# A change to a kernel

A Trainium2 kernel in raw Bass. Each change is traced through the code before it is run; then its result is given, and at the end why.

## The inputs

From the reference program:

~~~python
kernel_name = 'mk_adaln_d1_jaxref_r4_8d4f0b'
~~~

The reference program's inputs, by name, type and shape:

~~~text
L0_attn_x: float32 [8, 512, 256]
L0_attn_Wq: float32 [256, 256]
L0_attn_bq: float32 [256]
L0_attn_Wk: float32 [256, 256]
L0_attn_bk: float32 [256]
L0_attn_Wv: float32 [256, 256]
L0_attn_bv: float32 [256]
L0_attn_Wo: float32 [256, 256]
L0_attn_bo: float32 [256]
L0_ffn_weight: float32 [256, 256]
L0_ffn_bias: float32 [256]
L0_c: float32 [8, 256]
L0_wmod: float32 [256, 1536]
~~~

## The kernel

This version passes the check below.

~~~python
from contextlib import ExitStack
import concourse.bass as bass
from concourse import mybir
ALU = mybir.AluOpType
ACT = mybir.ActivationFunctionType
F32 = mybir.dt.float32
F32R = mybir.dt.float32r
F8 = mybir.dt.float8e4
I32 = mybir.dt.int32
AX_X = mybir.AxisListType.X
P = 128
HEADS = 16
LN_EPS = 1e-5
BLOCK = 32
FP6_MAX = 7.5
MX_EPS = 1e-30
TO_E4M3 = 64.0
TIE_DOWN = -(2.0 ** -21) / TO_E4M3
def adaln_block(nc, x, wq, bq, wk, bk, wv, bv, wo, bo, wf, bf, cond, wmod, out):
    B, L, D = x.shape
    NT = L // P
    NC = D // P
    DH = D // HEADS
    HC = HEADS // NC
    INV_SCALE = 1.0 / float(DH) ** 0.5
    NB = D // BLOCK
    MODS = wmod.shape[1] // D
    assert P % DH == 0 and L == 512 and D == 256
    OFFS = [0]
    while 2 * max(OFFS[-1], 1) < L or OFFS[-1] == 0:
        OFFS.append(max(1, 2 * OFFS[-1]))
    NO = len(OFFS)
    assert NO == 10
    SLOT = [2 * (n % 4) + n // 4 for n in range(8)] + [8, 10]
    NS = 11
    REST = NS
    SLOTS = NS + 1
    SCOL = 192
    CHUNKS = SLOTS // 4
    QK_POOL = [3, 6, 7, 9]
    QK_DVE = [n for n in range(NO) if n not in QK_POOL]
    V_EARLY = 4
    V_AT, HT_AT, XDT_AT, FFN_AT, SUM_AT, QKP_AT = [0, 0, 0, 1], 1, 6, [8, 8, 9, 9], [2, 3, 4], [5, 5, 10]
    QK_AT = {0: [4], 1: [5], 2: [8]}
    QUANT_AT, DEQUANT_AT, RESULT_AT = 3, 4, 9
    PV_POOL = [0, 2, 4, 6, 8]
    PV_DVE = [n for n in range(NO) if n not in PV_POOL]
    ORDER = [0, 1, REST] + list(range(2, NO))
    SETS = [[0, 1, 2, 3], [4, 5, 6, 7], [8, 9]]
    GABO, GA, GB, GBBF, CB, SB = range(6)
    NROWS, NATT = 6, 2
    rows_dram = nc.dram_tensor("mod_rows", [B, NROWS, D], F32, kind="Internal")
    cols_dram = nc.dram_tensor("mod_cols", [B, P, 2 * NC], F32, kind="Internal")
    with ExitStack() as ctx:
        def sb(name, shape, dt=F32):
            return ctx.enter_context(nc.sbuf_tensor(name, shape, dt))
        def sem(name):
            return ctx.enter_context(nc.semaphore(name))
        ps01, ps23, ps45, ps67 = (ctx.enter_context(nc.psum_tensor(f"ps{i}", [P, 2, 512], F32)) for i in range(4))
        ident = sb("ident", [P, P])
        sel_sum = sb("sel_sum", [P, 2, NC, 32])
        sel_bc = sb("sel_bc", [P, 4, NC, P], F32R)
        tie = sb("tie", [P, 1])
        minus_half = sb("minus_half", [P, NT])
        w_raw = sb("w_raw", [P, 5, NC, D])
        wT = sb("wT", [P, 5, NC, D])
        bias_rows = sb("bias_rows", [3 * NC, P])
        bias_cols = sb("bias_cols", [P, 3 * NC])
        wf_amax = sb("wf_amax", [P, NC * NB])
        wf_scale = sb("wf_scale", [P, NC * NB])
        wf_inv = sb("wf_inv", [P, NC * NB])
        wf_q = sb("wf_q", [P, NC * D], F8)
        cond_sb = sb("cond_sb", [B, D])
        cond_e = sb("cond_e", [B, D])
        cond_r = sb("cond_r", [B, D])
        silu = sb("silu", [B, D])
        siluT = sb("siluT", [P, NC, B])
        pv_sums = sb("pv_sums", [P, 3, NC, L])
        acc, acc_pool, pv_dve = (pv_sums[:, i] for i in range(3))
        wmod_sb = pv_sums[:, :, :, :].rearrange("p a c l -> p (a c l)").rearrange("p (k n) -> p k n", k=NC)
        pv_pool = sb("pv_pool", [P, 2, NC, L])
        mod = pv_pool[0:B, :, :, :].rearrange("p a c l -> p (a c l)")[:, 0:MODS * D].rearrange("b (m n) -> b m n", n=D)
        brow = sb("brow", [B, 2, D])
        sgn = sb("sgn", [B, 2, D])
        mag = sb("mag", [B, 2, D])
        rows8 = sb("rows8", [B, NROWS, D])
        cols8 = sb("cols8", [P, B, 2 * NC])
        rows_att = sb("rows_att", [P, NATT, D])
        rows_ffn = sb("rows_ffn", [P, NROWS - NATT, D])
        cols = sb("cols", [P, 2 * NC])
        x_in = sb("x_in", [P, NT, D])
        x_norm = sb("x_norm", [P, NT, D])
        hT = sb("hT", [P, NC, L])
        qT = sb("qT", [P, NC, L])
        kT = sb("kT", [P, NC, L])
        v_next = sb("v_next", [P, NC, L])
        sel_bc_f = v_next[:, :, :].rearrange("p c (s q) -> p c s q", q=P).rearrange("p c s q -> p (c s) q") \
            .rearrange("p (s c) q -> p s c q", c=NC)
        vT = sb("vT", [P, NC, L])
        v_sum_next = sb("v_sum_next", [P, NC])
        v_sum = sb("v_sum", [P, NC])
        sum1, negmean1, sq1, var1, rstd1, shift1 = (sb(nm, [P, NT]) for nm in
                                                    ("sum1", "negmean1", "sq1", "var1", "rstd1", "shift1"))
        stats2 = sb("stats2", [P, NT, 6])
        mean2, diff2, var2, negmean2, rstd2, shift2 = (sb(nm, [P, NT]) for nm in
                                                       ("mean2", "diff2", "var2", "negmean2", "rstd2", "shift2"))
        prod = sb("prod", [P, NO, NC, L])
        s_sb = sb("s_sb", [P, L])
        s2_sb = sb("s2_sb", [64, L])
        mx = sb("mx", [P, NT, HEADS])
        mx0 = sb("mx0", [P, NT, HEADS])
        em = sb("em", [P, NT, HEADS])
        d = sb("d", [P, NT, NS, HEADS])
        e = sb("e", [P, NT, NS, HEADS])
        w = sb("w", [P, NT, SLOTS, HEADS])
        z_sum = sb("z_sum", [P, NT, HEADS])
        z_all = sb("z_all", [P, NT, HEADS])
        z_inv = sb("z_inv", [P, NT, HEADS])
        w_split = sb("w_split", [P, NT, SLOTS, 2, HEADS], F32R)
        w_rows = sb("w_rows", [P, CHUNKS, L], F32R)
        wo_g = sb("wo_g", [P, NC, D])
        wf_g = sb("wf_g", [P, NC, D])
        x_res = sb("x_res", [P, NT, D])
        x_res_b = sb("x_res_b", [P, NT, D])
        x1 = sb("x1", [P, NT, D])
        x1_b = sb("x1_b", [P, NT, D])
        x1_norm = sb("x1_norm", [P, NT, D])
        h2 = sb("h2", [P, NT, D])
        amax = sb("amax", [P, NT * NB])
        mx_scale = sb("mx_scale", [P, NT * NB])
        mx_inv = sb("mx_inv", [P, NT * NB])
        zq = sb("zq", [P, NT * D])
        q8 = sb("q8", [P, NT * D], F8)
        xd = zq[:, :].rearrange("p (t c) -> p t c", c=D)
        xdT = sb("xdT", [P, NC, L])
        outb = sb("outb", [P, NT, D])
        s_small = sem("small_loaded")
        s_brow = sem("bias_rows_loaded")
        s_w_in = [sem(f"{nm}_loaded") for nm in ("wq", "wk", "wv", "wo", "wf")]
        s_wmod = [sem(f"wmod_{nm}_loaded") for nm in ("columns", "rows")]
        s_spill = sem("modulation_spilled")
        s_const = sem("constants_made")
        s_cset = sem("setup_dve_step")
        s_aset = sem("setup_act_step")
        s_pset = sem("setup_pe_step")
        s_selbc = sem("sel_bc_made")
        s_wTe = sem("weights_transposed")
        s_xin = sem("x_in_loaded")
        s_cols = sem("cols_loaded")
        s_rowsa = sem("attention_rows_loaded")
        s_rowsf = sem("ffn_rows_loaded")
        s_xres = sem("x_res_loaded")
        s_out = sem("out_stored")
        s_ln1 = sem("layer_norm1_act_step")
        s_var1 = sem("layer_norm1_variance_ready")
        s_rs1 = sem("layer_norm1_pool_step")
        s_ln2 = sem("layer_norm2_dve_step")
        s_var2 = sem("layer_norm2_variance_ready")
        s_rs2 = sem("layer_norm2_pool_step")
        s_xnorm = sem("x_norm_ready")
        s_hTp = sem("hT_in_psum")
        s_hT = sem("hT_ready")
        s_qkp = sem("qk_in_psum")
        s_qk = sem("qk_ready")
        s_vp = sem("v_in_psum")
        s_vn = sem("next_v_ready")
        s_v = sem("v_ready")
        s_prod = sem("prod_dve_ready")
        s_prodp = sem("prod_pool_ready")
        s_sp = sem("scores_in_psum")
        s_s = sem("scores_ready")
        s_T = sem("scores_by_token")
        s_sm = sem("softmax_dve_step")
        s_max = sem("max_ready")
        s_em = sem("exp_of_max_ready")
        s_d = sem("scores_less_max")
        s_e = sem("exps_ready")
        s_w = sem("weights_normalised")
        s_hi = sem("weights_high_part")
        s_lo = sem("weights_split")
        s_wrp = sem("weight_rows_in_psum")
        s_wr = sem("weight_rows_ready")
        s_bc = sem("weights_broadcast")
        s_acc0 = sem("acc_started")
        s_pv = sem("pv_product_done")
        s_pvadd = sem("pv_dve_step")
        s_pvpool = sem("pv_pool_added")
        s_o = sem("attention_out_ready")
        s_wog = sem("wo_gated")
        s_wfg = sem("wf_gated")
        s_xrb = sem("x_res_biased")
        s_yp = sem("y_in_psum")
        s_x1 = sem("x1_ready")
        s_x1b = sem("x1_biased")
        s_post = sem("post_dve_step")
        s_x1n = sem("x1_norm_ready")
        s_mod = sem("x1_norm_scaled")
        s_h2 = sem("h2_ready")
        s_z = sem("zq_ready")
        s_q8 = sem("q8_ready")
        s_xd = sem("xd_ready")
        s_xdTp = sem("xdT_in_psum")
        s_xdT = sem("xdT_ready")
        s_ffp = sem("ffn_in_psum")
        s_outb = sem("out_ready")
        CONST_SUM = 5 + 4 * NC
        CONST_BC = CONST_SUM + 3
        CONST_ALL = CONST_BC + NO - 1
        SETUP_COLS, SETUP_MOD, SETUP_WF, SETUP_ROWS = 6, 7, 13, 20
        NLN1, NRS1, NLN2, NRS2 = 3, 2, 3, 2
        NPOST = 3
        NSM = 5
        TILE = [(t // 2, (t % 2) * D) for t in range(NT)]
        QK_N, QP_N, PV_N = len(QK_DVE), len(QK_POOL), NO
        PP_N, PD_N = len(PV_POOL), len(PV_DVE)
        def by_token(ps):
            return ps[:, :, :].rearrange("p k (t c) -> p (k t) c", c=D)
        def over(small, n):
            return small.unsqueeze(2).broadcast_to([small.shape[0], small.shape[1], n])
        def iterations(eng, step):
            step(-2, True, False, False, False)
            step(-1, True, True, False, False)
            step(0, True, True, True, False)
            step(1, True, True, True, True)
            with eng.Fori(2, B - 2) as b:
                step(b, True, True, True, True)
            step(B - 2, False, True, True, True)
            step(B - 1, False, False, True, True)
            step(B, False, False, False, True)
        def first(b):
            return isinstance(b, int) and b == 0
        def b_is(b, value):
            return isinstance(b, int) and b == value
        block = ctx.enter_context(nc.Block())
        @block.sync
        def _(sp):
            sp.dma_start(cond_sb[:, :], cond).then_inc(s_small, 16)
            for i, v in enumerate((bq, bk, bv)):
                sp.dma_start(bias_rows[NC * i:NC * i + NC, :], v.rearrange("(c p) -> c p", p=P)).then_inc(s_small, 16)
            wmod_v = wmod.rearrange("(k p) n -> p k n", p=P)
            n_cols = 2 * D
            sp.dma_start(wmod_sb[:, :, 0:n_cols], wmod_v[:, :, 0:n_cols]).then_inc(s_wmod[0], 16)
            sp.dma_start(x_in[:, :, :], x[0].rearrange("(t p) c -> p t c", p=P)).then_inc(s_xin, 16)
            def weight(i):
                v = (wq, wk, wv, wo, wf)[i]
                sp.dma_start(w_raw[:, i, :, :], v.rearrange("(c p) k -> p c k", p=P)).then_inc(s_w_in[i], 16)
            for i in range(3):
                weight(i)
            sp.dma_start(wmod_sb[:, :, n_cols:], wmod_v[:, :, n_cols:]).then_inc(s_wmod[1], 16)
            weight(3)
            weight(4)
            sp.dma_start(brow[:, 0, :], bo.partition_broadcast(B)).then_inc(s_brow, 16)
            sp.dma_start(brow[:, 1, :], bf.partition_broadcast(B)).then_inc(s_brow, 16)
            sp.dma_start(x_res[:, :, :], x[0].rearrange("(t p) c -> p t c", p=P)).then_inc(s_xres, 16)
            def loads(b):
                sp.wait_ge(s_xnorm, b)
                sp.dma_start(x_in[:, :, :], x[b].rearrange("(t p) c -> p t c", p=P)).then_inc(s_xin, 16)
            def col_loads(b):
                sp.wait_ge(s_hT, b)
                sp.dma_start(cols[:, :], cols_dram.ap()[b]).then_inc(s_cols, 16)
            def step(b, ahead, pre, post):
                if ahead:
                    loads(b + 3)
                if post:
                    sp.wait_ge(s_x1b, b)
                    sp.wait_ge(s_wfg, b)
                    sp.wait_ge(s_h2, b)
                    sp.dma_start(rows_ffn[:, :, :],
                                 rows_dram.ap()[b, NATT:].partition_broadcast(P)).then_inc(s_rowsf, 16)
                if ahead:
                    col_loads(b + 3)
                if post:
                    sp.wait_ge(s_outb, b)
                    sp.dma_start(out[b - 1].rearrange("(t p) c -> p t c", p=P), outb[:, :, :]).then_inc(s_out, 16)
                if pre:
                    sp.wait_ge(s_wog, b + 1)
                    sp.wait_ge(s_xrb, b + 1)
                    sp.dma_start(x_res[:, :, :], x[b + 1].rearrange("(t p) c -> p t c", p=P)).then_inc(s_xres, 16)
                    sp.dma_start(rows_att[:, :, :],
                                 rows_dram.ap()[b + 1, 0:NATT].partition_broadcast(P)).then_inc(s_rowsa, 16)
            sp.wait_ge(s_cset, SETUP_COLS)
            sp.dma_start(cols_dram.ap().rearrange("b p k -> p b k"), cols8[:, :, :]).then_inc(s_spill, 16)
            loads(1)
            sp.wait_ge(s_spill, 16)
            sp.dma_start(cols[:, :], cols_dram.ap()[1]).then_inc(s_cols, 16)
            sp.wait_ge(s_cset, SETUP_ROWS)
            sp.dma_start(rows_dram.ap(), rows8[:, :, :]).then_inc(s_spill, 16)
            sp.wait_ge(s_spill, 32)
            sp.dma_start(rows_att[:, :, :], rows_dram.ap()[0, 0:NATT].partition_broadcast(P)).then_inc(s_rowsa, 16)
            sp.dma_start(rows_ffn[:, :, :], rows_dram.ap()[0, NATT:].partition_broadcast(P)).then_inc(s_rowsf, 16)
            loads(2)
            col_loads(2)
            step(0, True, True, False)
            with sp.Fori(1, B - 3) as b:
                step(b, True, True, True)
            step(B - 3, False, True, True)
            step(B - 2, False, True, True)
            step(B - 1, False, False, True)
            sp.wait_ge(s_outb, B)
            sp.dma_start(out[B - 1].rearrange("(t p) c -> p t c", p=P), outb[:, :, :]).then_inc(s_out, 16)
            sp.wait_ge(s_out, 16 * B)
        @block.gpsimd
        def _(pool):
            nc.gpsimd.memset(ident[:, :], 0.0).then_inc(s_const, 1)
            pool.wait_ge(s_const, 1)
            nc.gpsimd.affine_select(out=ident[:, :], in_=ident[:, :], compare_op=ALU.not_equal, fill=1.0, base=0,
                                    pattern=[[-1, P]], channel_multiplier=1).then_inc(s_const, 1)
            nc.gpsimd.memset(tie[:, :], TIE_DOWN).then_inc(s_const, 1)
            nc.gpsimd.memset(minus_half[:, :], -0.5).then_inc(s_const, 1)
            nc.gpsimd.memset(sel_sum[:, :, :, :], 1.0).then_inc(s_const, 1)
            pool.wait_ge(s_const, 5)
            n = 5
            for half_ in range(2):
                for c in range(NC):
                    base = 16 * half_ + HC * c
                    v = sel_sum[:, half_, c, :]
                    nc.gpsimd.affine_select(out=v, in_=v, compare_op=ALU.is_ge, fill=0.0, base=DH * base,
                                            pattern=[[-DH, 32]], channel_multiplier=1).then_inc(s_const, 1)
                    n += 1
                    pool.wait_ge(s_const, n)
                    nc.gpsimd.affine_select(out=v, in_=v, compare_op=ALU.is_ge, fill=0.0, base=DH - 1 - DH * base,
                                            pattern=[[DH, 32]], channel_multiplier=-1).then_inc(s_const, 1)
                    n += 1
            assert n == CONST_SUM
            nc.gpsimd.memset(sel_bc_f[:, :, :, :], 0.0).then_inc(s_const, 1)
            for part in range(2):
                pool.wait_ge(s_const, CONST_SUM + 1 + part)
                v = sel_bc_f[:, :, :, :].rearrange("p s c (g k) -> p s (c g) k", k=DH)
                nc.gpsimd.affine_select(out=v, in_=v, compare_op=ALU.not_equal, fill=1.0, base=-16 * part,
                                        pattern=[[-32, 4], [-1, HEADS], [0, DH]],
                                        channel_multiplier=1).then_inc(s_const, 1)
            for n in range(1, NO):
                nc.gpsimd.memset(prod[:, n, :, 0:OFFS[n]], 0.0).then_inc(s_const, 1)
            def gate_projection(b):
                pool.wait_ge(s_rowsa, 16 * b + 16)
                if first(b):
                    pool.wait_ge(s_wTe, 4)
                else:
                    pool.wait_ge(s_yp, b)
                nc.gpsimd.tensor_tensor(wo_g[:, :, :], wT[:, 3, :, :],
                                        rows_att[:, GA:GA + 1, :].broadcast_to([P, NC, D]), ALU.mult).then_inc(s_wog, 1)
            def bias_x(b):
                pool.wait_ge(s_xres, 16 * b + 16)
                if not first(b):
                    pool.wait_ge(s_x1, b)
                nc.gpsimd.tensor_tensor(x_res_b[:, :, :], x_res[:, :, :],
                                        rows_att[:, GABO:GABO + 1, :].broadcast_to([P, NT, D]),
                                        ALU.add).then_inc(s_xrb, 1)
            def ffn_row(i):
                return rows_ffn[:, i - NATT:i - NATT + 1, :]
            def gate_ffn(b):
                if first(b):
                    pool.wait_ge(s_wTe, 5)
                else:
                    pool.wait_ge(s_ffp, b)
                nc.gpsimd.tensor_tensor(wf_g[:, :, :], wT[:, 4, :, :],
                                        ffn_row(GB).broadcast_to([P, NC, D]), ALU.mult).then_inc(s_wfg, 1)
            def rstd_before(b):
                pool.wait_ge(s_var1, b + 1)
                nc.gpsimd.tensor_tensor(rstd1[:, :], var1[:, :], minus_half[:, :], ALU.pow).then_inc(s_rs1, 1)
                pool.wait_ge(s_rs1, NRS1 * b + 1)
                nc.gpsimd.tensor_tensor(shift1[:, :], negmean1[:, :], rstd1[:, :], ALU.mult).then_inc(s_rs1, 1)
            def rstd_after(b):
                pool.wait_ge(s_var2, b + 1)
                nc.gpsimd.tensor_tensor(rstd2[:, :], var2[:, :], minus_half[:, :], ALU.pow).then_inc(s_rs2, 1)
                pool.wait_ge(s_rs2, NRS2 * b + 1)
                nc.gpsimd.tensor_tensor(shift2[:, :], negmean2[:, :], rstd2[:, :], ALU.mult).then_inc(s_rs2, 1)
            def qk_product(b, n):
                o = OFFS[n]
                if n == QK_POOL[0]:
                    pool.wait_ge(s_qk, 2 * NC * (b + 1))
                    if not first(b):
                        pool.wait_ge(s_sp, b)
                nc.gpsimd.tensor_tensor(prod[:, n, :, o:L], qT[:, :, o:L], kT[:, :, 0:L - o],
                                        ALU.mult).then_inc(s_prodp, 1)
            def bias_x1(b):
                pool.wait_ge(s_x1, b + 1)
                nc.gpsimd.tensor_tensor(x1_b[:, :, :], x1[:, :, :], ffn_row(GBBF).broadcast_to([P, NT, D]),
                                        ALU.add).then_inc(s_x1b, 1)
            def modulate(b):
                pool.wait_ge(s_rowsf, 16 * b + 16)
                pool.wait_ge(s_x1n, b + 1)
                nc.gpsimd.tensor_tensor(x1_norm[:, :, :], x1_norm[:, :, :], ffn_row(CB).broadcast_to([P, NT, D]),
                                        ALU.mult).then_inc(s_mod, 1)
                pool.wait_ge(s_mod, b + 1)
                nc.gpsimd.tensor_tensor(h2[:, :, :], x1_norm[:, :, :], ffn_row(SB).broadcast_to([P, NT, D]),
                                        ALU.add).then_inc(s_h2, 1)
            def pv_add(b, j):
                n = PV_POOL[j + 1]
                o = OFFS[n]
                pool.wait_ge(s_pv, PV_N * b + n + 1)
                if j:
                    pool.wait_ge(s_pvpool, (PP_N - 1) * b + j)
                nc.gpsimd.tensor_tensor(acc_pool[:, :, o:L], acc_pool[:, :, o:L], pv_pool[:, j % 2, :, o:L],
                                        ALU.add).then_inc(s_pvpool, 1)
            def step(b, norm, pre, main, post):
                if pre:
                    qk_product(b + 1, QK_POOL[0])
                if norm and not main:
                    rstd_before(b + 2)
                if pre:
                    for n in QK_POOL[1:]:
                        qk_product(b + 1, n)
                if norm and main:
                    rstd_before(b + 2)
                if post:
                    rstd_after(b - 1)
                    modulate(b - 1)
                    bias_x1(b - 1)
                    gate_ffn(b - 1)
                if main:
                    pv_add(b, 0)
                    pv_add(b, 1)
                    gate_projection(b)
                    pv_add(b, 2)
                    pv_add(b, 3)
                    bias_x(b)
            iterations(pool, step)
        @block.tensor
        def _(pe):
            pe.wait_ge(s_const, 3)
            pe.wait_ge(s_cset, 3)
            for k in range(NC):
                mm = nc.tensor.transpose(ps23[:, 0, B * k:B * k + B], silu[:, P * k:P * k + P], ident[0:B, 0:B])
            mm.then_inc(s_pset, 1)
            def modulation(dst, j):
                for k in range(NC):
                    mm = nc.tensor.matmul(dst, siluT[:, k, :], wmod_sb[:, k, 512 * j:512 * j + 512],
                                          start=(k == 0), stop=(k == NC - 1))
                return mm
            pe.wait_ge(s_aset, 2)
            pe.wait_ge(s_wmod[0], 16)
            modulation(ps45[0:B, 0, :], 0).then_inc(s_pset, 1)
            pe.wait_ge(s_cset, 5)
            for j in range(2 * NC):
                mm = nc.tensor.transpose(ps23[:, 1, B * j:B * j + B], mod[:, j // NC, P * (j % NC):P * (j % NC) + P],
                                         ident[0:B, 0:B])
            pe.wait_ge(s_small, 64)
            mm = nc.tensor.transpose(ps23[:, 1, 64:64 + 3 * NC], bias_rows[:, :], ident[0:3 * NC, 0:3 * NC])
            mm.then_inc(s_pset, 1)
            def weight_transposes(i):
                if i < 4:
                    pe.wait_ge(s_w_in[i], 16)
                if i == 3:
                    pe.wait_ge(s_wTe, 3)
                if i == 4:
                    pe.wait_ge(s_cset, SETUP_WF)
                ps = (ps01, ps67, ps45, ps45, ps67)[i]
                for k in range(NC):
                    for c in range(NC):
                        mm = nc.tensor.transpose(ps[:, k, P * c:P * c + P], w_raw[:, i, c, P * k:P * k + P],
                                                 ident[:, :])
                mm.then_inc(s_pset, 1)
            def other_modulation():
                pe.wait_ge(s_wmod[1], 16)
                pe.wait_ge(s_wTe, 2)
                modulation(ps67[0:B, 0, :], 1)
                modulation(ps67[0:B, 1, :], 2).then_inc(s_pset, 1)
            for i in range(3):
                weight_transposes(i)
            def h_transposes(b):
                pe.wait_ge(s_xnorm, b + 1)
                if first(b):
                    pe.wait_ge(s_cset, SETUP_COLS)
                else:
                    pe.wait_ge(s_vn, b)
                for t in range(NT):
                    for c in range(NC):
                        mm = nc.tensor.transpose(ps23[:, c, P * t:P * t + P], x_norm[:, t, P * c:P * c + P],
                                                 ident[:, :])
                mm.then_inc(s_hTp, 1)
            def qk(b, j):
                if j == 0:
                    pe.wait_ge(s_hT, b + 1)
                    if first(b):
                        pe.wait_ge(s_wTe, 3)
                    else:
                        pe.wait_ge(s_s, 2 * b)
                if j >= NC:
                    pe.wait_ge(s_qk, 2 * NC * b + j - NC + 1)
                for k in range(NC):
                    mm = nc.tensor.matmul(ps01[:, j % NC, :], wT[:, j // NC, k, P * (j % NC):P * (j % NC) + P],
                                          hT[:, k, :], start=(k == 0), stop=(k == NC - 1))
                mm.then_inc(s_qkp, 1)
            def v_piece(b, piece):
                j, k = piece // NC, piece % NC
                if piece == 0:
                    if first(b):
                        pe.wait_ge(s_hT, 1)
                    else:
                        pe.wait_ge(s_d, b)
                mm = nc.tensor.matmul(ps23[:, j, :], wT[:, 2, k, P * j:P * j + P], hT[:, k, :],
                                      start=(k == 0), stop=(k == NC - 1))
                if piece == NC * NC - 1:
                    mm.then_inc(s_vp, 1)
            def head_sums(b, which):
                pe.wait_ge(s_prod, QK_N * b + sum(n <= max(SETS[which]) for n in QK_DVE))
                pe.wait_ge(s_prodp, QP_N * b + sum(n <= max(SETS[which]) for n in QK_POOL))
                if which == 0 and first(b):
                    pe.wait_ge(s_const, CONST_ALL)
                for c in range(NC):
                    for g, n in enumerate(SETS[which]):
                        mm = nc.tensor.matmul(ps01[32 * g:32 * g + 32, which // 2, :],
                                              sel_sum[:, which % 2, c, :], prod[:, n, c, :],
                                              start=(c == 0 and which != 1), stop=(c == NC - 1 and which != 0),
                                              skip_group_check=True)
                if which == 2:
                    mm.then_inc(s_sp, 1)
            def scores_by_token(b, norm, post):
                pe.wait_ge(s_s, 2 * b + 2)
                if norm:
                    pe.wait_ge(s_hT, b + 2)
                if post:
                    pe.wait_ge(s_outb, b - 1)
                for t in range(NT):
                    col = SCOL * (t % 2)
                    nc.tensor.transpose(ps23[:, t // 2, col:col + P], s_sb[:, P * t:P * t + P], ident[:, :])
                    mm = nc.tensor.transpose(ps23[:, t // 2, col + P:col + SCOL], s2_sb[:, P * t:P * t + P],
                                             ident[0:64, 0:64])
                mm.then_inc(s_T, 1)
            def weight_rows(b, post):
                pe.wait_ge(s_lo, b + 1)
                for j in range(CHUNKS):
                    if j == 2 and post:
                        pe.wait_ge(s_x1, b)
                    dst = (ps45[:, 0, :], ps45[:, 1, :], ps67[:, 0, :])[j]
                    for t in range(NT):
                        mm = nc.tensor.transpose(
                            dst[:, P * t:P * t + P],
                            w_split[:, t, 4 * j:4 * j + 4, :, :].bitcast(F32).rearrange("p s a h -> p (s a h)"),
                            ident[:, :])
                    mm.then_inc(s_wrp, 1)
            def broadcast(b, k):
                s = REST if ORDER[k] == REST else SLOT[ORDER[k]]
                ps = (ps45, ps67)[k % 2]
                if k == 0 and first(b):
                    pe.wait_ge(s_selbc, 1)
                if k == 2 or k == 3:
                    pe.wait_ge(s_pv, PV_N * b + k - 1)
                if k == 4:
                    pe.wait_ge(s_acc0, b + 1)
                if k >= 5:
                    pe.wait_ge(s_pv, PV_N * b + k - 2)
                pe.wait_ge(s_wr, CHUNKS * b + max(s // 4 + 1, min(k + 2, CHUNKS)))
                for c in range(NC):
                    mm = nc.tensor.matmul(ps[:, c, :], sel_bc[:, s % 4, c, :], w_rows[:, s // 4, :],
                                          start=True, stop=True)
                mm.then_inc(s_bc, 1)
            def project(b):
                pe.wait_ge(s_wog, b + 1)
                pe.wait_ge(s_pvpool, (PP_N - 1) * (b + 1))
                def half(t, part, start):
                    k2, col = TILE[t]
                    for k in range(NC):
                        mm = nc.tensor.matmul(ps67[:, k2, col:col + D], part[:, k, P * t:P * t + P], wo_g[:, k, :],
                                              start=start and k == 0, stop=not start and k == NC - 1)
                    return mm
                half(0, acc_pool, True)
                half(2, acc_pool, True)
                pe.wait_ge(s_o, b + 1)
                half(0, acc, False)
                half(1, acc_pool, True)
                half(1, acc, False)
                half(2, acc, False)
                half(3, acc_pool, True)
                mm = half(3, acc, False)
                mm.then_inc(s_yp, 1)
            def xd_transposes(b, norm, pre):
                pe.wait_ge(s_xd, b + 1)
                if norm:
                    pe.wait_ge(s_hT, b + 4)
                elif pre:
                    pe.wait_ge(s_vn, b + 3)
                for t in range(NT):
                    for c in range(NC):
                        mm = nc.tensor.transpose(ps23[:, c, P * t:P * t + P], xd[:, t, P * c:P * c + P], ident[:, :])
                mm.then_inc(s_xdTp, 1)
            def ffn(b, t):
                if t == 0:
                    pe.wait_ge(s_xdT, b + 1)
                    pe.wait_ge(s_wfg, b + 1)
                k2, col = TILE[t]
                for k in range(NC):
                    mm = nc.tensor.matmul(ps23[:, k2, col:col + D], xdT[:, k, P * t:P * t + P], wf_g[:, k, :],
                                          start=(k == 0), stop=(k == NC - 1))
                if t == NT - 1:
                    mm.then_inc(s_ffp, 1)
            def step(b, norm, pre, main, post):
                if post:
                    project(b - 1)
                if pre:
                    for i in range(V_EARLY):
                        v_piece(b + 1, i)
                if b_is(b, -1):
                    other_modulation()
                    weight_transposes(3)
                if main:
                    weight_rows(b, post)
                fill = [[] for _ in ORDER]
                if pre:
                    for i in range(V_EARLY, NC * NC):
                        fill[V_AT[i]] += [lambda i=i: v_piece(b + 1, i)]
                if norm:
                    fill[HT_AT if main else SUM_AT[2] + 1] += [lambda: h_transposes(b + 2)]
                if pre and not main:
                    fill[SUM_AT[2] + 1] += [lambda: scores_by_token(b + 1, norm, post)]
                if pre:
                    for i in range(3):
                        fill[SUM_AT[i]] += [lambda i=i: head_sums(b + 1, i)]
                if post:
                    fill[XDT_AT] += [lambda: xd_transposes(b - 1, norm, pre)]
                    for t in range(NT):
                        fill[FFN_AT[t]] += [lambda t=t: ffn(b - 1, t)]
                if norm:
                    for j in range(2 * NC - 1):
                        fill[QKP_AT[j]] += [lambda j=j: qk(b + 2, j)]
                if pre and main:
                    fill[NO] += [lambda: scores_by_token(b + 1, norm, post)]
                if norm:
                    fill[NO] += [lambda: qk(b + 2, 2 * NC - 1)]
                for k in range(len(ORDER)):
                    if main:
                        broadcast(b, k)
                    for f in fill[k]:
                        f()
                if b_is(b, -1):
                    weight_transposes(4)
            iterations(pe, step)
        def evacuate_qk(act, b, j):
            act.wait_ge(s_qkp, 2 * NC * b + j + 1)
            if j == 0 and first(b):
                act.wait_ge(s_cset, SETUP_COLS)
            nc.scalar.activation((qT, kT)[j // NC][:, j % NC, :], ps01[:, j % NC, :], ACT.Identity,
                                 bias=bias_cols[:, j:j + 1]).then_inc(s_qk, 1)
        def evacuate_v(act, b):
            if not first(b):
                act.wait_ge(s_v, 2 * b)
            act.wait_ge(s_vp, b + 1)
            for c in range(NC):
                ins = nc.scalar.activation(v_next[:, c, :], ps23[:, c, :], ACT.Identity,
                                           bias=bias_cols[:, 2 * NC + c:2 * NC + c + 1],
                                           accum_out=v_sum_next[:, c:c + 1])
            ins.then_inc(s_vn, 1)
        @block.scalar
        def _(act):
            act.wait_ge(s_small, 64)
            nc.scalar.activation(cond_e[:, :], cond_sb[:, :], ACT.Exp, scale=-1.0).then_inc(s_aset, 1)
            act.wait_ge(s_pset, 1)
            nc.scalar.activation(siluT[:, :, :], ps23[:, 0, 0:NC * B].rearrange("p (k b) -> p k b", b=B),
                                 ACT.Copy).then_inc(s_aset, 1)
            def evacuate_weight(i):
                act.wait_ge(s_pset, 4 + i + (i >= 3))
                ps = (ps01, ps67, ps45, ps45, ps67)[i]
                nc.scalar.activation(wT[:, i, :, :], ps[:, :, 0:D], ACT.Copy).then_inc(s_wTe, 1)
            def norm(src, dst, rstd, shift, done):
                for t in range(NT):
                    ins = nc.scalar.activation(dst[:, t, :], src[:, t, :], ACT.Identity,
                                               scale=rstd[:, t:t + 1], bias=shift[:, t:t + 1])
                ins.then_inc(done, 1)
            def statistics_before(b):
                act.wait_ge(s_xin, 16 * b + 16)
                if not first(b):
                    act.wait_ge(s_hTp, b)
                for t in range(NT):
                    ins = nc.scalar.activation(x_norm[:, t, :], x_in[:, t, :], ACT.Identity,
                                               accum_out=sum1[:, t:t + 1])
                ins.then_inc(s_ln1, 1)
                act.wait_ge(s_ln1, NLN1 * b + 1)
                nc.scalar.activation(negmean1[:, :], sum1[:, :], ACT.Copy, scale=-1.0 / D).then_inc(s_ln1, 1)
                act.wait_ge(s_ln1, NLN1 * b + 2)
                for t in range(NT):
                    ins = nc.scalar.activation(x_norm[:, t, :], x_in[:, t, :], ACT.Square, bias=negmean1[:, t:t + 1],
                                               accum_out=sq1[:, t:t + 1])
                ins.then_inc(s_ln1, 1)
                act.wait_ge(s_ln1, NLN1 * b + 3)
                nc.scalar.activation(var1[:, :], sq1[:, :], ACT.Copy, scale=1.0 / D, bias=LN_EPS).then_inc(s_var1, 1)
            def norm_before(b):
                act.wait_ge(s_rs1, NRS1 * (b + 1))
                norm(x_in, x_norm, rstd1, shift1, s_xnorm)
            def norm_after(b):
                act.wait_ge(s_rs2, NRS2 * (b + 1))
                if not first(b):
                    act.wait_ge(s_h2, b)
                norm(x1, x1_norm, rstd2, shift2, s_x1n)
            def h_modulated(b):
                act.wait_ge(s_hTp, b + 1)
                if first(b):
                    act.wait_ge(s_cset, SETUP_COLS)
                    mod_cols = cols8[:, 0, :]
                else:
                    act.wait_ge(s_cols, 16 * b)
                    mod_cols = cols
                if not first(b):
                    act.wait_ge(s_vp, b)
                for c in range(NC):
                    ins = nc.scalar.activation(hT[:, c, :], ps23[:, c, :], ACT.Identity,
                                               scale=mod_cols[:, NC + c:NC + c + 1], bias=mod_cols[:, c:c + 1])
                ins.then_inc(s_hT, 1)
            def step(b, norm, pre, main, post):
                if main:
                    act.wait_ge(s_vn, b + 1)
                    if not first(b):
                        act.wait_ge(s_pv, PV_N * b)
                    nc.scalar.activation(vT[:, :, :], v_next[:, :, :], ACT.Copy).then_inc(s_v, 1)
                    if not first(b):
                        act.wait_ge(s_acc0, b)
                    nc.scalar.activation(v_sum[:, :], v_sum_next[:, :], ACT.Copy).then_inc(s_v, 1)
                    act.wait_ge(s_max, b + 1)
                    nc.scalar.activation(em[:, :, :], mx0[:, :, :], ACT.Exp, scale=-INV_SCALE).then_inc(s_em, 1)
                    act.wait_ge(s_d, b + 1)
                    nc.scalar.activation(e[:, :, :, :], d[:, :, :, :], ACT.Exp, scale=INV_SCALE).then_inc(s_e, 1)
                if norm:
                    statistics_before(b + 2)
                if main:
                    act.wait_ge(s_w, b + 1)
                    nc.scalar.activation(w_split[:, :, :, 0, :], w[:, :, :, :], ACT.Copy).then_inc(s_hi, 1)
                if pre:
                    evacuate_v(act, b + 1)
                if main:
                    for j in range(CHUNKS):
                        act.wait_ge(s_wrp, CHUNKS * b + j + 1)
                        src = (ps45[:, 0, :], ps45[:, 1, :], ps67[:, 0, :])[j]
                        nc.scalar.activation(w_rows[:, j, :], src, ACT.Copy).then_inc(s_wr, 1)
                if norm:
                    norm_before(b + 2)
                if b_is(b, -2):
                    for i in range(3):
                        evacuate_weight(i)
                    act.wait_ge(s_const, CONST_BC)
                    nc.scalar.activation(sel_bc[:, :, :, :], sel_bc_f[:, :, :, :], ACT.Copy).then_inc(s_selbc, 1)
                if b_is(b, -1):
                    evacuate_weight(3)
                if post:
                    norm_after(b - 1)
                if main:
                    act.wait_ge(s_bc, (NO + 1) * b + ORDER.index(REST) + 1)
                    for c in range(NC):
                        ins = nc.scalar.activation(acc[:, c, :], ps45[:, c, :], ACT.Copy, scale=v_sum[:, c:c + 1])
                    ins.then_inc(s_acc0, 1)
                if norm:
                    h_modulated(b + 2)
                if pre:
                    act.wait_ge(s_sp, b + 2)
                    nc.scalar.activation(s_sb[:, :], ps01[:, 0, :], ACT.Copy).then_inc(s_s, 1)
                    nc.scalar.activation(s2_sb[:, :], ps01[0:64, 1, :], ACT.Copy).then_inc(s_s, 1)
                if post:
                    act.wait_ge(s_const, 3)
                    act.wait_ge(s_z, b)
                    nc.scalar.activation(q8[:, :], zq[:, :], ACT.Identity, bias=tie[:, 0:1],
                                         saturate=False).then_inc(s_q8, 1)
                    act.wait_ge(s_xdTp, b)
                    for c in range(NC):
                        ins = nc.scalar.activation(xdT[:, c, :], ps23[:, c, :], ACT.Copy)
                    ins.then_inc(s_xdT, 1)
                if norm:
                    for j in range(2 * NC):
                        evacuate_qk(act, b + 2, j)
                if b_is(b, -1):
                    evacuate_weight(4)
            iterations(act, step)
        @block.vector
        def _(dve):
            def chain(s, per, b):
                k = [0]
                def link(ins):
                    k[0] += 1
                    ins.then_inc(s, 1)
                    dve.wait_ge(s, per * b + k[0])
                return link, k
            link, k = chain(s_cset, 0, 0)
            dve.wait_ge(s_aset, 1)
            link(nc.vector.tensor_scalar(cond_e[:, :], cond_e[:, :], 1.0, None, ALU.add))
            link(nc.vector.reciprocal(cond_r[:, :], cond_e[:, :]))
            link(nc.vector.tensor_tensor(silu[:, :], cond_sb[:, :], cond_r[:, :], ALU.mult))
            dve.wait_ge(s_pset, 2)
            mod_flat = mod[:, :, :].rearrange("b m n -> b (m n)")
            link(nc.vector.tensor_copy(mod_flat[:, 0:2 * D], ps45[0:B, 0, :]))
            link(nc.vector.tensor_scalar(mod[:, 1, :], mod[:, 1, :], 1.0, None, ALU.add))
            dve.wait_ge(s_pset, 3)
            nc.vector.tensor_copy(bias_cols[:, :], ps23[:, 1, 64:64 + 3 * NC])
            link(nc.vector.tensor_copy(cols8[:, :, :], ps23[:, 1, 0:2 * NC * B].rearrange("p (j b) -> p b j", b=B)))
            assert k[0] == SETUP_COLS
            def setup_after():
                link, k = chain(s_cset, 0, 0)
                k[0] = SETUP_COLS
                dve.wait_ge(s_pset, 7)
                link(nc.vector.tensor_copy(mod_flat[:, 2 * D:], ps67[0:B, :, :].rearrange("b k n -> b (k n)")))
                assert k[0] == SETUP_MOD
                dve.wait_ge(s_w_in[4], 16)
                dve.wait_ge(s_const, 3)
                wf_b = w_raw[:, 4, :, :].rearrange("p c (g k) -> p (c g) k", k=BLOCK)
                wf_qb = wf_q[:, :].rearrange("p (g k) -> p g k", k=BLOCK)
                link(nc.vector.tensor_reduce(wf_amax[:, :], wf_b, AX_X, ALU.max, apply_absolute_value=True))
                link(nc.vector.tensor_scalar(wf_scale[:, :], wf_amax[:, :], TO_E4M3 / FP6_MAX, TO_E4M3 * MX_EPS,
                                             ALU.mult, ALU.max))
                link(nc.vector.reciprocal(wf_inv[:, :], wf_scale[:, :]))
                link(nc.vector.tensor_tensor(wf_b, wf_b, over(wf_inv[:, :], BLOCK), ALU.mult))
                link(nc.vector.tensor_scalar(wf_q[:, :], w_raw[:, 4, :, :].rearrange("p c k -> p (c k)"), TIE_DOWN,
                                             None, ALU.add, saturate=False))
                link(nc.vector.tensor_tensor(wf_b, wf_qb, over(wf_scale[:, :], BLOCK), ALU.mult))
                assert k[0] == SETUP_WF
                for i, m in enumerate((2, 5)):
                    nc.vector.tensor_scalar(sgn[:, i, :], mod[:, m, :], 0.0, 2.0, ALU.is_ge, ALU.mult)
                    link(nc.vector.tensor_scalar(mag[:, i, :], mod[:, m, :], -1.0, None, ALU.mult))
                    link(nc.vector.scalar_tensor_tensor(out=mag[:, i, :], in0=mod[:, m, :], scalar=0.25,
                                                        in1=mag[:, i, :], op0=ALU.max, op1=ALU.max))
                nc.vector.tensor_scalar(rows8[:, CB, :], mod[:, 4, :], 1.0, None, ALU.add)
                link(nc.vector.tensor_copy(rows8[:, SB, :], mod[:, 3, :]))
                link(nc.vector.scalar_tensor_tensor(out=rows8[:, GA:GB + 1, :], in0=sgn[:, :, :], scalar=-1.0,
                                                    in1=mag[:, :, :], op0=ALU.add, op1=ALU.mult))
                dve.wait_ge(s_brow, 32)
                link(nc.vector.tensor_tensor(rows8[:, GABO:GBBF + 1:GBBF - GABO, :], rows8[:, GA:GB + 1, :],
                                             brow[:, :, :], ALU.mult))
                assert k[0] == SETUP_ROWS
            def variance_after(b):
                link, k = chain(s_ln2, NLN2, b)
                dve.wait_ge(s_x1, b + 1)
                for t in range(NT):
                    nc.vector.bn_stats(stats2[:, t, :], x1[:, t, :])
                link(nc.vector.engine_nop())
                nc.vector.tensor_tensor(mean2[:, :], stats2[:, :, 1], stats2[:, :, 4], ALU.add)
                nc.vector.tensor_tensor(diff2[:, :], stats2[:, :, 1], stats2[:, :, 4], ALU.subtract)
                link(nc.vector.tensor_tensor(var2[:, :], stats2[:, :, 2], stats2[:, :, 5], ALU.add))
                nc.vector.tensor_scalar(negmean2[:, :], mean2[:, :], -0.5, None, ALU.mult)
                nc.vector.tensor_scalar(var2[:, :], var2[:, :], 1.0 / D, LN_EPS, ALU.mult, ALU.add)
                link(nc.vector.scalar_tensor_tensor(out=diff2[:, :], in0=diff2[:, :], scalar=0.25, in1=diff2[:, :],
                                                    op0=ALU.mult, op1=ALU.mult))
                nc.vector.tensor_tensor(var2[:, :], var2[:, :], diff2[:, :], ALU.add).then_inc(s_var2, 1)
                assert k[0] == NLN2
            def qk_product(b, n):
                if n == QK_DVE[0]:
                    dve.wait_ge(s_qk, 2 * NC * (b + 1))
                    if not first(b):
                        dve.wait_ge(s_sp, b)
                o = OFFS[n]
                nc.vector.tensor_tensor(prod[:, n, :, o:L], qT[:, :, o:L], kT[:, :, 0:L - o],
                                        ALU.mult).then_inc(s_prod, 1)
            def residual(b):
                dve.wait_ge(s_yp, b + 1)
                dve.wait_ge(s_xrb, b + 1)
                if not first(b):
                    dve.wait_ge(s_x1b, b)
                nc.vector.tensor_tensor(x1[:, :, :], by_token(ps67), x_res_b[:, :, :], ALU.add).then_inc(s_x1, 1)
            def block_maxima(b):
                dve.wait_ge(s_h2, b + 1)
                nc.vector.tensor_reduce(amax[:, :], h2[:, :, :].rearrange("p t (g k) -> p (t g) k", k=BLOCK), AX_X,
                                        ALU.max, apply_absolute_value=True).then_inc(s_post, 1)
            def quantise(b):
                link, k = chain(s_post, NPOST, b)
                k[0] = 1
                dve.wait_ge(s_post, NPOST * b + 1)
                link(nc.vector.tensor_scalar(mx_scale[:, :], amax[:, :], TO_E4M3 / FP6_MAX, TO_E4M3 * MX_EPS,
                                             ALU.mult, ALU.max))
                link(nc.vector.reciprocal(mx_inv[:, :], mx_scale[:, :]))
                assert k[0] == NPOST
                if not first(b):
                    dve.wait_ge(s_xdTp, b)
                nc.vector.tensor_tensor(zq[:, :].rearrange("p (g k) -> p g k", k=BLOCK),
                                        h2[:, :, :].rearrange("p t (g k) -> p (t g) k", k=BLOCK),
                                        over(mx_inv[:, :], BLOCK), ALU.mult).then_inc(s_z, 1)
            def dequantise(b):
                dve.wait_ge(s_const, 1)
                dve.wait_ge(s_q8, b + 1)
                nc.vector.tensor_tensor(xd[:, :, :].rearrange("p t (g k) -> p (t g) k", k=BLOCK),
                                        q8[:, :].rearrange("p (g k) -> p g k", k=BLOCK),
                                        over(mx_scale[:, :], BLOCK), ALU.mult).then_inc(s_xd, 1)
            def result(b):
                dve.wait_ge(s_ffp, b + 1)
                dve.wait_ge(s_x1b, b + 1)
                if not first(b):
                    dve.wait_ge(s_out, 16 * b)
                nc.vector.tensor_tensor(outb[:, :, :], by_token(ps23), x1_b[:, :, :], ALU.add).then_inc(s_outb, 1)
            def scores_view(k2, order):
                v = ps23[:, k2, 0:2 * SCOL].rearrange("p (t s h) -> p t s h", t=2, h=HEADS)[:, :, 0:NS, :]
                return v.rearrange(f"p t s h -> {order}")
            def softmax_max(b):
                link, k = chain(s_sm, NSM, b)
                dve.wait_ge(s_T, b + 1)
                for k2 in range(2):
                    ins = nc.vector.tensor_reduce(mx[:, 2 * k2:2 * k2 + 2, :], scores_view(k2, "p t h s"), AX_X,
                                                  ALU.max)
                link(ins)
                nc.vector.tensor_scalar(mx0[:, :, :], mx[:, :, :], 0.0, None, ALU.max).then_inc(s_max, 1)
                dve.wait_ge(s_max, b + 1)
                for k2 in range(2):
                    ins = nc.vector.tensor_tensor(
                        d[:, 2 * k2:2 * k2 + 2, :, :], scores_view(k2, "p t s h"),
                        mx0[:, 2 * k2:2 * k2 + 2, :].unsqueeze(2).broadcast_to([P, 2, NS, HEADS]), ALU.subtract)
                ins.then_inc(s_d, 1)
            def per_head(v, n):
                return v[:, :, :].unsqueeze(2).broadcast_to([P, NT, n, HEADS])
            def softmax_weights(b):
                link, k = chain(s_sm, NSM, b)
                k[0] = 1
                dve.wait_ge(s_em, b + 1)
                dve.wait_ge(s_e, b + 1)
                link(nc.vector.tensor_tensor(w[:, :, 0:NS, :], e[:, :, :, :], per_head(em, NS), ALU.subtract))
                link(nc.vector.tensor_reduce(z_sum[:, :, :], w[:, :, 0:NS, :].rearrange("p t s h -> p t h s"), AX_X,
                                             ALU.add))
                link(nc.vector.scalar_tensor_tensor(out=z_all[:, :, :], in0=em[:, :, :], scalar=float(L),
                                                    in1=z_sum[:, :, :], op0=ALU.mult, op1=ALU.add))
                link(nc.vector.reciprocal(z_inv[:, :, :], z_all[:, :, :]))
                nc.vector.tensor_tensor(w[:, :, REST, :], em[:, :, :], z_inv[:, :, :], ALU.mult)
                nc.vector.tensor_tensor(w[:, :, 0:NS, :], w[:, :, 0:NS, :], per_head(z_inv, NS),
                                        ALU.mult).then_inc(s_w, 1)
                assert k[0] == NSM
            def softmax_low(b):
                dve.wait_ge(s_hi, b + 1)
                nc.vector.tensor_tensor(w_split[:, :, :, 1, :], w[:, :, :, :],
                                        w_split[:, :, :, 0, :].bitcast(F32), ALU.subtract).then_inc(s_lo, 1)
            def pv(b, between):
                link, k = chain(s_pvadd, PD_N - 1, b)
                jp = 0
                for n in range(NO):
                    o = OFFS[n]
                    k_pos = ORDER.index(n)
                    ps = (ps45, ps67)[k_pos % 2]
                    dve.wait_ge(s_bc, (NO + 1) * b + k_pos + 1)
                    if n == 0:
                        dve.wait_ge(s_v, 2 * b + 1)
                        dst = acc_pool
                        if not first(b):
                            dve.wait_ge(s_yp, b)
                    elif n in PV_POOL:
                        dst = pv_pool[:, jp % 2]
                        if jp >= 2:
                            dve.wait_ge(s_pvpool, (PP_N - 1) * b + jp - 1)
                        jp += 1
                    else:
                        dst = pv_dve
                    dst = dst[:, :, :]
                    nc.vector.tensor_tensor(dst[:, :, o:L], ps[:, :, o:L], vT[:, :, 0:L - o],
                                            ALU.mult).then_inc(s_pv, 1)
                    between(n)
                    if n in PV_DVE:
                        if n == PV_DVE[0]:
                            dve.wait_ge(s_acc0, b + 1)
                        dve.wait_ge(s_pv, PV_N * b + n + 1)
                        add = nc.vector.tensor_tensor(acc[:, :, o:L], acc[:, :, o:L], pv_dve[:, :, o:L], ALU.add)
                        if n < PV_DVE[-1]:
                            link(add)
                        else:
                            add.then_inc(s_o, 1)
            def step(b, norm, pre, main, post):
                def between(n):
                    if pre:
                        for m in QK_AT.get(n, []):
                            qk_product(b + 1, m)
                    if post and n == QUANT_AT:
                        block_maxima(b - 1)
                        quantise(b - 1)
                    if post and n == DEQUANT_AT:
                        dequantise(b - 1)
                    if post and n == RESULT_AT:
                        result(b - 1)
                if main:
                    softmax_max(b)
                if pre:
                    qk_product(b + 1, QK_DVE[0])
                if main:
                    softmax_weights(b)
                if pre:
                    qk_product(b + 1, QK_DVE[1])
                if main:
                    softmax_low(b)
                if pre:
                    qk_product(b + 1, QK_DVE[2])
                if post:
                    residual(b - 1)
                    variance_after(b - 1)
                if main:
                    pv(b, between)
                else:
                    for n in range(NO):
                        between(n)
                if b_is(b, -1):
                    setup_after()
            iterations(dve, step)
_INS = ["L0_attn_x", "L0_attn_Wq", "L0_attn_bq", "L0_attn_Wk", "L0_attn_bk", "L0_attn_Wv", "L0_attn_bv", "L0_attn_Wo",
        "L0_attn_bo", "L0_ffn_weight", "L0_ffn_bias", "L0_c", "L0_wmod"]
def kernel(**inputs):
    import numpy as np
    import concourse.bacc as bacc
    from concourse.bass_utils import run_bass_kernel_spmd
    nc = bacc.Bacc("TRN2", target_bir_lowering=False, num_devices=1)
    arrays, args = {}, []
    for name in _INS:
        a = np.ascontiguousarray(inputs[name])
        arrays[f"in_{name}"] = a
        args.append(nc.dram_tensor(f"in_{name}", a.shape, mybir.dt.from_np(a.dtype), kind="ExternalInput").ap())
    out = nc.dram_tensor("out_x", arrays["in_L0_attn_x"].shape, F32, kind="ExternalOutput").ap()
    adaln_block(nc, *args, out)
    r = run_bass_kernel_spmd(nc, [arrays], core_ids=[0])
    return r.results[0]["out_x"]
~~~

## The check

Each version is built for the chip and then run in the instruction-level simulator with its race detector on. The run must end, and the outputs must be finite and agree with the reference within bounds. A version can fail by a data race, a semaphore race, a deadlock, NaN or inf, wrong values, a read of memory that it has not written, or a refusal by the build. The simulator fills memory that was never written with NaN and refuses most reads of bytes that still belong to an earlier tile.

## Change 1, to the kernel above

~~~diff
--- before.py
+++ after.py
@@ -39,7 +39,7 @@
     CHUNKS = SLOTS // 4
     QK_POOL = [3, 6, 7, 9]
     QK_DVE = [n for n in range(NO) if n not in QK_POOL]
-    V_EARLY = 4
+    V_EARLY = 2
     V_AT, HT_AT, XDT_AT, FFN_AT, SUM_AT, QKP_AT = [0, 0, 0, 1], 1, 6, [8, 8, 9, 9], [2, 3, 4], [5, 5, 10]
     QK_AT = {0: [4], 1: [5], 2: [8]}
     QUANT_AT, DEQUANT_AT, RESULT_AT = 3, 4, 9
~~~

### Trace

1. The diff has one hunk: `V_EARLY` goes from 4 to 2. `NC` is 2, so `NC * NC` is 4 pieces. `for i in range(V_EARLY): v_piece(b + 1, i)` now issues pieces 0 and 1. `for i in range(V_EARLY, NC * NC)` was empty and now puts pieces 2 and 3 at `fill[V_AT[i]]`. Touched are PSUM `ps23` (both banks), `hT`, and semaphore `s_vp`. No buffer, shape or operand changes.

2. Indices. `V_AT` unpacks to `[0, 0, 0, 1]`, so piece 2 goes to `fill[0]` and piece 3 to `fill[1]`. `j, k = piece // NC, piece % NC` gives pieces 0 and 1 as bank 0 (k=0 start, k=1 stop) and pieces 2 and 3 as bank 1. Each bank still has its own complete start/stop group. `mm.then_inc(s_vp, 1)` fires only for piece 3, so the only increment now follows `fill[1]`.

3. PE order in a step with both pre and main: `project`, pieces 0 and 1, `weight_rows(b)`, `broadcast(b, 0)`, piece 2, `broadcast(b, 1)`, piece 3, then `h_transposes(b + 2)`. Piece 3 precedes the transposes because the pre loop appends to `fill[1]` first. Could the transposes overwrite a live bank? They come after piece 3 and after `pe.wait_ge(s_vn, b)` on their own index, so that question closes.

4. First trips. At b=-2 `pre` is False, so there are no pieces. At b=-1 `pre` is True and `main` is False. PE issues pieces (0,0) and (0,1) after `pe.wait_ge(s_hT, 1)`, then `other_modulation()`, which needs `s_wmod[1]` at 16 and `s_wTe` at 2, then `weight_transposes(3)`, which needs `s_w_in[3]` and `s_wTe` at 3. ACT gave the three `s_wTe` counts in its step -2. No broadcast is issued, so pieces 2 and 3 follow.

5. Does ACT block at b=-1? It runs `statistics_before(1)` and then `evacuate_v(act, 0)`, waiting for `s_vp` at 1. Nothing PE must pass before piece 3 comes from a later ACT instruction: `evacuate_weight(3)` supplies `s_wTe` 4, which PE does not await here. `s_vp` reaches 1, `s_vn` reaches 1, and `h_transposes(1)` at `fill[5]` waits for `s_xnorm` 2 from the later `norm_before(1)`. This step completes.

6. Step 0 on ACT (norm, pre, main, post all but post true). The order is the copy to `vT`, `v_sum`, `em`, `e`, `statistics_before(2)`, `act.wait_ge(s_w, 1)` and the copy with `s_hi`, then `evacuate_v(act, 1)`. That call has `act.wait_ge(s_v, 2)`, met by the two copies, and `act.wait_ge(s_vp, b + 1)` with b=1, thus `s_vp >= 2`. Only afterwards comes the loop with `act.wait_ge(s_wrp, CHUNKS * b + j + 1)` and the copies into `w_rows` that increment `s_wr`.

7. Step 0 on PE. Piece (1,0) waits for `s_d` at 1, which DVE supplies in `softmax_max(0)`. Pieces (1,0) and (1,1) run without an increment. `weight_rows(0)` waits for `s_lo` at 1; DVE `softmax_low(0)` needs `s_hi` 1, already given before `evacuate_v`. Three transposed chunks bring `s_wrp` to 3.

8. `broadcast(0, 0)`: `ORDER[0]` is 0 and `SLOT[0]` is 0, so the wait is `pe.wait_ge(s_wr, 0 + max(1, min(2, 3)))`, that is `s_wr >= 2`. Is there any increment of `s_wr` elsewhere? The only one is the ACT loop of step 6, behind `evacuate_v(act, 1)`. `s_wr` is 0.

9. The cycle is therefore: PE at `broadcast(0, 0)` needs `s_wr` 2; ACT needs `s_vp` 2 before making any `w_rows`; `s_vp` is 1 and its second increment is on piece (1,3), behind both `broadcast(0, 0)` and `broadcast(0, 1)` in PE's stream. The Trainium skill's architecture page describes each engine as having its own instruction stream, synchronised only by semaphores, so neither wait can be bypassed. With the old value, piece (1,3) preceded `weight_rows(0)`.

10. Could another fault arise before that point? The new delay of bank 1 writes in step 0 never comes into play. The bank 0 writes of pieces (1,0) and (1,1) still sit behind `s_d`, which follows DVE's last read of the scores in `ps23`; they were there before. At b=-1, bank 1 is written after `s_hT` 1, which follows ACT's reads of `hT`'s source for both banks. `other_modulation` and `weight_transposes(3)` touch only `ps67` and `ps45`. No race is met first.

11. Weighing: a circular wait between PE and ACT is certain on every schedule at the first main step with `pre`, and no fault precedes it. The forecast is a deadlock at step 0.

Verdict before the run: it deadlocks (chance of passing: 2 in 100).

### Result

The version deadlocked.

~~~text
DeadlockException: Deadlock detected!
simulate(): machine quiescent with 34 timeline(s) still parked — deadlock:
  core 0 I-1484: parked on SemWait { wait: SyncWait { sync_type: semaphore, id: 133, ant_name: Some("v_in_psum"), wait_mode: sem_ge_imm, wait_value: Some(2), wait_reg: None }, receive_overhead_ns: 8 }
  core 0 I-1887: parked on SemWait { wait: SyncWait { sync_type: semaphore, id: 151, ant_name: Some("weights_broadcast"), wait_mode: sem_ge_imm, wait_value: Some(1), wait_reg: None }, receive_overhead_ns: 11 }
  core 0 I-237: parked on SemWait { wait: SyncWait { sync_type: semaphore, id: 153, ant_name: Some("pv_product_done"), wait_mode: sem_ge_imm, wait_value: Some(3), wait_reg: None }, receive_overhead_ns: 35 }
[cut]
~~~

## Trying a fix

Step 9 found it: `v_in_psum` parked at 2 is `evacuate_v(act, 1)`; `weights_broadcast` at 1 and `pv_product_done` at 3 are DVE and Pool downstream. The message is cut before PE's `s_wr` wait. ACT must fill `w_rows` before awaiting `s_vp`; moving `evacuate_v` keeps `V_EARLY = 2`.

~~~diff
--- before.py
+++ after.py
@@ -715,6 +715,4 @@
                     act.wait_ge(s_w, b + 1)
                     nc.scalar.activation(w_split[:, :, :, 0, :], w[:, :, :, :], ACT.Copy).then_inc(s_hi, 1)
-                if pre:
-                    evacuate_v(act, b + 1)
                 if main:
                     for j in range(CHUNKS):
@@ -722,4 +720,6 @@
                         src = (ps45[:, 0, :], ps45[:, 1, :], ps67[:, 0, :])[j]
                         nc.scalar.activation(w_rows[:, j, :], src, ACT.Copy).then_inc(s_wr, 1)
+                if pre:
+                    evacuate_v(act, b + 1)
                 if norm:
                     norm_before(b + 2)
~~~

The three `w_rows` copies need only `s_wrp`, so `s_wr` reaches the 3 that `broadcast(b, 1)` awaits; neither of the first two broadcasts waits on `s_pv`, so piece 3 issues and `evacuate_v` proceeds. It still precedes `norm_before` and `h_modulated`, and `h_transposes` still waits for `s_vn`. Per-step counts are unchanged, and at b=-1 the order is too. The risk is a hidden ordering that relied on the earlier evacuation; none appears in the `v_next` or `ps23` accesses. Chance of passing: 95 in 100.

The patched version passed the check.

The run confirms that three copies into `w_rows` ahead of `evacuate_v` cure the cycle with `V_EARLY = 2` kept; the patched version was not run on a chip. No needless order is added, since piece 3 itself sits behind `broadcast(b, 1)`. Given up is the evacuation of V before those copies. That the left-out lines hold PE's `s_wr` wait is inferred from `broadcast(0, 0)` in the code; the printed lines do not show it.

## Why change 1 failed

The deciding rule, that engines run their own streams and synchronise only through semaphores, is from the Trainium skill's architecture page. A wait that stands ahead of an increment in one stream holds that increment back until the wait is met.

Before the change, all four pieces of the V product were issued before `weight_rows`, so no V piece depended on ACT's `w_rows` copies of the same step. By the same rule a chip would hang too (not run).

The trace in hindsight. The forecast was right. Steps 6 to 9 decided it, and they hold. The message confirms the ACT wait and its value. It also settles that ACT gets through step -1, as step 5 argued, since both of ACT's waits for `v_in_psum` at 2, in `evacuate_v(act, 1)` and later in `h_modulated(2)`, stand in its step 0, and `evacuate_v(act, 1)` comes first. PE's wait rests on the code, as the printed message does not include it. The patched version passed with pieces 2 and 3 still behind the broadcasts, so no second fault was hidden from the check.

To carry over. When matmuls whose last one carries a semaphore increment are moved later in PE's stream, check each wait they now stand behind: if its increment comes, directly or through other engines, only after a wait for the moved increment, the streams lock.
